# A change to a kernel

A Trainium2 kernel in raw Bass. Each change is traced through the code before it is run; then its result is given, and at the end why.

## The inputs

From the reference program:

~~~python
kernel_name = 'mk_adaln_attn_ffn_d2_seqx_r4_5018b5'
~~~

The reference program's inputs, by name, type and shape:

~~~text
x: float32 [8, 256, 256]
cond_1024: float32 [8, 256]
L0_cond_Wx: float32 [256, 1024]
L0_cond_Wh: float32 [256, 1024]
L0_cond_b: float32 [1024]
L0_attn_Wq: float32 [256, 256]
L0_attn_Wk: float32 [256, 256]
L0_attn_Wv: float32 [256, 256]
L0_attn_Wo: float32 [256, 256]
L0_cond2_Wx: float32 [256, 256]
L0_cond2_Wh: float32 [256, 256]
L0_cond2_b: float32 [256]
L0_ffn_Wm: float32 [256, 256]
L0_ffn_bm: float32 [256]
L0_ffn_expert_emb: float32 [32, 16]
L0_ffn_W1: float32 [16, 32, 128]
L0_ffn_b1: float32 [16, 128]
L0_ffn_W2: float32 [16, 128, 32]
L0_ffn_b2: float32 [16, 32]
L0_ffn_Wo: float32 [256, 256]
L0_ffn_bo: float32 [256]
L1_cond_Wx: float32 [256, 1024]
L1_cond_Wh: float32 [256, 1024]
L1_cond_b: float32 [1024]
L1_attn_Wq: float32 [256, 256]
L1_attn_bq: float32 [256]
L1_attn_Wk: float32 [256, 256]
L1_attn_bk: float32 [256]
L1_attn_Wv: float32 [256, 2048]
L1_attn_bv: float32 [2048]
L1_attn_gamma: float32 [256]
L1_attn_beta: float32 [256]
L1_cond2_W_z: float32 [256, 256]
L1_cond2_U_z: float32 [256, 256]
L1_cond2_C_z: float32 [256, 256]
L1_cond2_b_z: float32 [256]
L1_cond2_W_r: float32 [256, 256]
L1_cond2_U_r: float32 [256, 256]
L1_cond2_C_r: float32 [256, 256]
L1_cond2_b_r: float32 [256]
L1_cond2_W: float32 [256, 256]
L1_cond2_U: float32 [256, 256]
L1_cond2_C: float32 [256, 256]
L1_cond2_b: float32 [256]
L1_ffn_Wg: float32 [8, 256]
L1_ffn_routing_bias: float32 [8]
L1_ffn_W1: float32 [8, 682, 256]
L1_ffn_W2: float32 [8, 682, 256]
L1_ffn_W3: float32 [8, 256, 682]
L1_ffn_Ws1: float32 [682, 256]
L1_ffn_Ws2: float32 [682, 256]
L1_ffn_Ws3: float32 [256, 682]
~~~

## The kernel

This version passes the check below. Parts that the changes do not touch are left out, as marked.

~~~python
import math
from contextlib import ExitStack
from dataclasses import dataclass
import numpy as np
import concourse.bass as bass
from concourse import mybir
F32 = mybir.dt.float32
F16 = mybir.dt.float16
U32 = mybir.dt.uint32
ALU = mybir.AluOpType
ACT = mybir.ActivationFunctionType
AX_X = mybir.AxisListType.X
P = 128
B = 8
T = 256
D = 256
KT = D // P
C = 16
CW = C * B
HALF = CW // 2
QS = 4
QW = QS * B
NCH = T // C
LAG = 4
NI = NCH + LAG
S = 64.0
G4 = 4 * D
HD = 32
NH = D // HD
E1 = 16
EPS_Z = 1e-6
E2 = 8
EA = E2 + 1
# ... lines 34 to 47 left out
    return (routes if slot in (6, 8, 9, 10, 11, 14, 15) else attends if slot in (0, 2, 3, 4, 5, 7) else
            emits if slot == 1 else lambda i: False)
# ... lines 50 to 55 left out
def split_matmul(pe, out, w, x, start, last=False):
# ... lines 57 to 63 left out
def pipeline_one(nc, t, xs, hs1, x2d, late, qkv):
    with ExitStack() as ctx:
        def sb(name, shape, dt=F32):
            return ctx.enter_context(nc.sbuf_tensor(name, shape, dt))
        def sem(name):
            return ctx.enter_context(nc.semaphore(name))
# ... lines 70 to 125 left out
        rt = sb("rt", [P, 8, NH, E1])
        sm = sb("sm", [P, 2, NH])
        wts = sb("wts", [P, NH, E1])
# ... lines 129 to 132 left out
        acc = tile("acc", F32)
# ... lines 134 to 244 left out
        with ExitStack() as st:
            def stage(name, shape):
                return st.enter_context(nc.sbuf_tensor("st_" + name, shape, F32))
# ... lines 248 to 337 left out
        tk_hi, route, route_t, wt_hi = (sem(n) for n in ("tk_hi", "route", "route_t", "wt_hi"))
# ... lines 339 to 462 left out
        def _(pe):
            def lstm_step(i, slot):
# ... lines 465 to 468 left out
                for w, part in ((w_hi, 0), (w_lo, 0), (w_hi, 1)):
                    if part == 1:
                        pe.wait_ge(l_lo, n)
                    for ae, name in on:
                        for k in range(KT):
                            for j in range(4):
                                last = pe.matmul(gate_block(ae, j, par), lh[:, part, ae, k, u, :],
                                                 columns(w[name], k, j), start=False, stop=(part == 1 and k == KT - 1),
                                                 skip_group_check=True, tile_position=(0, j * 32))
                last.then_inc(l_pe, 1)
            def project_steps(i, slot):
                a_next = i < NCH and slot in (1, 5, 9, 13) and not (i == NCH - 1 and slot == 13)
                e_next = LAG <= i < NI and slot in (3, 6, 10, 14)
                par = (slot // QS + 1) % 2
# ... lines 483 to 493 left out
            def rnn_step(i, slot):
# ... lines 495 to 498 left out
                prev = (s - 1) % C * B
# ... lines 500 to 507 left out
                for m in range(KT):
                    for k in range(KT):
                        last = pe.matmul(g_c[:, s, m, :], w_hi["c_wh"][:, k, m * P:(m + 1) * P],
                                         c_hl[:, k, prev:prev + B], start=False, stop=(k == KT - 1),
                                         skip_group_check=True)
                last.then_inc(c_pe, 1)
            def misc(i, slot):
# ... lines 515 to 524 left out
                elif slot == 1:
                    pe.wait_ge(om_split, i - LAG + 1)
                    for m in range(KT):
                        o = z[:, m * P:(m + 1) * P]
                        pe.matmul(o, bias("f_bo", m), ones2[:, :], start=(m == 0), stop=False,
                                  skip_group_check=True)
# ... lines 531 to 542 left out
                elif slot in (6, 9):
                    r = slice(0, HALF) if slot == 6 else slice(HALF, CW)
                    pe.wait_ge(c_lo, (i - 2) * C + (C // 2 if slot == 6 else C))
                    for m in range(KT):
                        o = z[:, m * HALF:(m + 1) * HALF]
                        pe.matmul(o, bias("f_bm", m), ones2[:, 0:HALF], start=(m == 0), stop=False,
                                  skip_group_check=True)
# ... lines 550 to 564 left out
                elif slot == 15:
                    for m in range(KT):
                        for b2, wt in ((b2_hi, wt_h), (b2_lo, wt_h), (b2_hi, wt_l)):
                            last = pe.matmul(z[:, m * P:(m + 1) * P], b2[:, m * P:(m + 1) * P], wt[:, :],
                                             start=(m == 0 and b2 is b2_hi and wt is wt_h), stop=(wt is wt_l),
                                             skip_group_check=True)
# ... lines 571 to 639 left out
            def norm_var(u):
# ... lines 641 to 644 left out
                for j in range(n):
                    for k in range(KT):
                        last = pe.matmul(xy[1][:, c + j:c + j + 1], sq[u % 2][:, k, j * CW:(j + 1) * CW],
                                         mean_w[:, 0:1], start=(c + j == 0 and k == 0), stop=(k == KT - 1),
                                         skip_group_check=True)
# ... lines 650 to 657 left out
            def condition(m):
# ... lines 659 to 662 left out
                pe.matmul(o, s_gb[0:1, m * P:(m + 1) * P], s_one[0:1, :], start=(m == 0), stop=False,
                          skip_group_check=True)
                for k in range(KT):
                    last = pe.matmul(o, s_c[:, k, m * P:(m + 1) * P], s_cz[:, k, :], start=False, stop=(k == KT - 1),
                                     skip_group_check=True)
# ... lines 668 to 705 left out
        def _(act):
            def gates(i, slot):
                act.wait_ge(l_turn, i * C + slot + 1)
                act.activation(gl[:, :].rearrange("p (m b) -> p m b", b=B),
                               gt[:, :].rearrange("p (m n) -> p m n", n=32)[:, :, slot % QS * B:(slot % QS + 1) * B],
                               ACT.Tanh, scale=1.0 / (2 * S)).then_inc(l_act, 1)
# ... lines 712 to 723 left out
            def rnn_tanh(i, slot):
# ... lines 725 to 729 left out
                act.activation(c_hh[:, :, s * B:(s + 1) * B], g_c[:, s, :, :], ACT.Tanh,
                               scale=1.0 / S).then_inc(c_hi, 1)
                act.activation(c32[:, :].rearrange("p (k b) -> p k b", b=B), g_c[:, s, :, :], ACT.Tanh,
                               scale=1.0 / S).then_inc(c_32, 1)
# ... lines 734 to 745 left out
            def misc(i, slot):
# ... lines 747 to 765 left out
                if slot in (6, 9) and routes(i):
                    act.wait_ge(z_full, Z_AT[i, slot] + 1)
                    act.activation(tk_h[:, :, :], z[:, 0:KT * HALF].rearrange("p (k n) -> p k n", n=HALF), ACT.Copy,
                                   scale=1.0 / S).then_inc(tk_hi, 1)
# ... lines 770 to 777 left out
                elif slot == 15 and routes(i):
                    act.wait_ge(z_full, Z_AT[i, slot] + 1)
                    act.activation(b2s[:, :, :], z[:, 0:D].rearrange("p (k n) -> p k n", n=CW), ACT.Copy,
                                   scale=1.0 / S).then_inc(z_free, 1)
# ... lines 782 to 879 left out
        def _(dve):
# ... lines 881 to 1057 left out
            def prepare(i, slot):
# ... lines 1059 to 1069 left out
                if n == 2:
                    dve.tensor_reduce(s_bv[:, :], s_b8[:, :, :], AX_X, ALU.add).then_inc(v_sum, 1)
# ... lines 1072 to 1084 left out
            def norm_root(r):
# ... lines 1086 to 1088 left out
                dve.reciprocal(y, y).then_inc(n_root, 1)
# ... lines 1090 to 1188 left out
GM = 3
NG = NT // GM
# ... lines 1191 to 1201 left out
PJ_SCALE = (float(DK) ** -0.5 / S, 1.0 / S, 1.0 / S)
def attention_two(nc, t, hs1, attd, x2d, m12_h, m12_l, late, qkv, att_sent, m3_staged):
    with ExitStack() as ctx:
        def sb(name, shape, dt=F32):
            return ctx.enter_context(nc.sbuf_tensor(name, shape, dt))
        def sem(name):
            return ctx.enter_context(nc.semaphore(name))
# ... lines 1209 to 1225 left out
        pj_full, pj_hi, pj_lo = (sem(n) for n in ("pj_full", "pj_hi", "pj_lo"))
        sc_pe, neg_max, exp_done, t_pe, pt_hi, pt_lo, pv_pe = (
            sem(n) for n in ("sc_pe", "neg_max", "exp_done", "t_pe", "pt_hi", "pt_lo", "pv_pe"))
        r_done, att_done = sem("r_done"), sem("att_done")
        rooms = carve(qkv)
        xps = pj[:, :, :].rearrange("p s n -> p (s n)")[:, 0:D]
        rows_in, rows_out, x_tr, x_out, early, early_att = (
            sem("first_" + n) for n in ("in", "out", "tr", "x", "rinv", "att"))
        rinv0, att0 = sb("rinv0", [P, 1]), sb("att0", [P, HV])
        m_stage = [sb(f"m_stage{j}", [P, NT // 3, P]) for j in range(2)]
        m_staged = [sem(f"m_staged{j}") for j in range(2)]
        m_split = sem("m_split")
        m_set = sem("m_set")
# ... lines 1239 to 1266 left out
        def _(sp):
            rows = attd[0:B * T * D].rearrange("(b h s p j) -> b p h s j", h=NH, s=TT, p=P, j=HV)
            for b in range(B):
                if b == B - 1:
                    sp.wait_ge(early_att, 1)
                    sp.dma_start(rows[b, :, 0:1, 0, :], att0[:, :].unsqueeze(1)).then_inc(rows_out, 16)
                    sp.dma_start(rooms["x2r"], x2d[:, :, LAG * CW:(LAG + 1) * CW]).then_inc(rows_in, 16)
                    for n in range(4):
                        sp.dma_start(down_piece(hs1, n), t["m_w3"][:, GM * n:GM * (n + 1), :]).then_inc(m3_staged[n], 16)
# ... lines 1276 to 1286 left out
        def _(pe):
            def project(b, j, half):
# ... lines 1289 to 1300 left out
                else:
                    pe.matmul(o, ones2[:, 0:P], brow[:, 2 * D:3 * D], start=(half == 0), stop=False,
                              skip_group_check=True)
# ... lines 1304 to 1308 left out
            def scores(p):
# ... lines 1310 to 1312 left out
                if p >= 2:
                    pe.wait_ge(exp_done, 2 * (2 * p - 2))
# ... lines 1315 to 1325 left out
            def turn(g):
                pe.wait_ge(exp_done, 2 * (g + 1))
# ... lines 1328 to 1330 left out
                for s_ in range(TT):
                    for u in range(TT):
                        last = pe.matmul(pt[g % 2][:, u, s_ * P:(s_ + 1) * P], prob[:, g % 2, s_, u * P:(u + 1) * P],
                                         ident[:, :], is_transpose=True, start=first, stop=True,
                                         skip_group_check=True)
# ... lines 1336 to 1377 left out
        def _(act):
            def flat(a):
                return a.rearrange("p k n -> p (k n)")
            def exps(g):
# ... lines 1382 to 1387 left out
                for s_ in range(TT):
                    act.activation(prob[:, g % 2, s_, :], sc[g % 4][:, s_, :], ACT.Exp, bias=nmax[:, g % 4, s_:s_ + 1],
                                   accum_out=sums[:, b % 2, h, s_:s_ + 1]).then_inc(exp_done, 1)
            def high(g):
# ... lines 1392 to 1394 left out
                act.activation(flat(pt_h[:, g % 2]), flat(pt[g % 2][:, :, :]), ACT.Copy).then_inc(pt_hi, 1)
            def projected(b, j):
# ... lines 1397 to 1401 left out
                act.activation(flat((q_h, k_h, v_h)[j][b % 2][:, :, :]), flat(pj_bank(b, j)[:, :, :]), ACT.Copy,
                               scale=PJ_SCALE[j]).then_inc(pj_hi, 1)
# ... lines 1404 to 1415 left out
        def _(dve):
# ... lines 1417 to 1421 left out
            def row_max(g):
                dve.wait_ge(sc_pe, g // 2 + 1)
                if g >= 4:
                    dve.wait_ge(exp_done, 2 * (g - 3))
# ... lines 1426 to 1430 left out
            def inverse(b):
                dve.wait_ge(exp_done, 2 * NH * (b + 1))
                if b > 0:
                    dve.wait_ge(att_done, b)
                dve.reciprocal(rinv[:, :, :], sums[:, b % 2]).then_inc(r_done, 1)
# ... lines 1436 to 1449 left out
            for g in range(GH + 2):
# ... lines 1451 to 1465 left out
                if g == GH - NH + 2:
                    dve.wait_ge(pv_pe, GH - NH + 1)
                    dve.reciprocal(rinv0[:, :], sums[:, (B - 1) % 2, 0, 0:1]).then_inc(early, 1)
                    dve.wait_ge(early, 1)
                    dve.tensor_scalar(att0[:, :], po[:, 0, 0, :], rinv0[:, 0:1], None, ALU.mult).then_inc(early_att, 1)
            x0, gx_h, gx_l = hs1[:, :, 0:CW], rooms["gx_h"], rooms["gx_l"]
            dve.wait_ge(x_tr, 1)
            dve.tensor_tensor(x0.rearrange("p k (t b) -> p k t b", b=B),
                              xps.rearrange("p (k b t) -> p k t b", k=KT, b=B),
                              rooms["x2r"].rearrange("p k (t b) -> p k t b", b=B), ALU.add).then_inc(x_out, 1)
            dve.wait_ge(x_out, 1)
            dve.tensor_copy(gx_h, x0).then_inc(x_out, 1)
            dve.wait_ge(x_out, 2)
# ... lines 1479 to 1493 stand in the diff
    j = n % 4
    return arena[:, j // 2, (6 + 6 * (j % 2)) * CW:(12 + 6 * (j % 2)) * CW].rearrange("p (e d) -> p e d", d=D)
def tile_expert(tile):
    return min(tile // HFULL, E2)
LAST_TILE = [(e + 1) * HFULL - 1 for e in range(E2)] + [NT - 1]
DONE_AT = {LAST_TILE[e] // GM: e for e in range(EA)}
# ... lines 1500 to 1502 left out
def pipeline_two(nc, t, arena, attd, x2d, m12_h, m12_l, late, qkv, att_sent, m3_staged, out):
    with ExitStack() as ctx:
        def sb(name, shape, dt=F32):
            return ctx.enter_context(nc.sbuf_tensor(name, shape, dt))
        def sem(name):
            return ctx.enter_context(nc.semaphore(name))
        m3_h, m3_l = sb("m3_h", [P, NT, D], F16), sb("m3_l", [P, NT, D], F16)
        gx_w, gu_w, wg, vt_h, vt_l = late.gx_w, late.gu_w, late.wg, late.vt_h, late.vt_l
        rrow, ones2, ident_h, own, iota = late.rrow, late.ones2, late.ident_h, late.own, late.iota
        ident = qkv.ident
        th, a32 = (qkv.w[:, 3 * j:3 * j + 3].rearrange("p j k n -> p (j k n)").bitcast(F32)
                   .rearrange("p (u n) -> p u n", u=2) for j in range(2))
# ... lines 1515 to 1555 stand in the diff
            n = (i - 1) * NG + slot - lag
            return n if 0 <= n < NEG else None
        def scans(i):
            return i < NCH
        def summed(n):
            return n // NG * EA + sum(g < n % NG for g in DONE_AT)
# ... lines 1562 to 1568 stand in the diff
                    first = False
                w = (lambda k, m=m: gx_w[0][:, k, m * P:(m + 1) * P], lambda k, m=m: gx_w[1][:, k, m * P:(m + 1) * P])
                r = slice(half * HALF, (half + 1) * HALF)
                last = split_matmul(pe, o, w, (lambda k: gx_h[:, k, r], lambda k: gx_l[:, k, r]), False)
            return last
        def piece(n):
            tiles = slice(GM * n, GM * (n + 1))
            return down_piece(arena, n), m3_h[:, tiles, :], m3_l[:, tiles, :]
        def load_row(queue, c, b, done):
            o = c * (C * D) + b * T * D
            queue.dma_start(attr[b * C:(b + 1) * C, :],
                            attd[o:o + C * D].rearrange("(t d) -> t d", d=D)).then_inc(done, 16)
        def load_x2(queue, c, done):
            queue.dma_start(x2r[:, :, :], x2d[:, :, (c + LAG) * CW:(c + LAG + 1) * CW]).then_inc(done, 16)
        def load_piece(queue, n):
            queue.dma_start(piece(n)[0], t["m_w3"][:, GM * n:GM * (n + 1), :]).then_inc(m3_staged[n % 4], 16)
# ... lines 1585 to 1588 left out
        def turn_rows(pe):
            for k in range(KT):
                last = pe.matmul(z[:, k * P:(k + 1) * P], attr[:, k * P:(k + 1) * P], ident[:, :], is_transpose=True,
                                 start=(k == 0), stop=True, skip_group_check=True)
            return last
        def add_rows(dve, dst):
            return dve.tensor_tensor(dst.rearrange("p k (t b) -> p k t b", b=B),
                                     z[:, 0:D].rearrange("p (k b t) -> p k t b", k=KT, b=B),
                                     x2r[:, :, :].rearrange("p k (t b) -> p k t b", b=B), ALU.add)
        with ExitStack() as st:
            cleared = st.enter_context(nc.semaphore("f_cleared"))
            block = st.enter_context(nc.Block())
            @block.gpsimd
            def _(pool):
# ... lines 1603 to 1608 stand in the diff
            def _(pe):
                project_half(pe, 0)
        block = ctx.enter_context(nc.Block())
        @block.sync
        def _(sp):
# ... lines 1614 to 1618 left out
            for c in range(2, NCH):
                sp.wait_ge(x3_done, c - 1)
                load_rows(sp, c, rows_in)
                if c >= 3:
                    sp.wait_ge(out_done, c - 2)
                    sp.dma_start(out[:, :, (c - 3) * CW:(c - 2) * CW], outc[:, :, :]).then_inc(out_sent, 16)
            for c in range(NCH - 3, NCH):
                sp.wait_ge(out_done, c + 1)
                sp.dma_start(out[:, :, c * CW:(c + 1) * CW], outc[:, :, :]).then_inc(out_sent, 16)
            sp.wait_ge(out_sent, 16 * NCH)
        @block.tensor
# ... lines 1630 to 1666 stand in the diff
                n = group(i, slot, 0)
                if n is None:
                    return
                par = (i - 1) % 2
                if slot == 0:
                    pe.wait_ge(h_lo, i * C)
                if n >= 2:
                    pe.wait_ge(a_done, n - 1)
                for mat, bank in enumerate((p1[n % 2], p2[n % 2])):
                    for j in range(GM):
                        w = (lambda k: m12_h[:, mat, k, GM * slot + j, :], lambda k: m12_l[:, mat, k, GM * slot + j, :])
                        last = split_matmul(pe, bank[:, j * CW:(j + 1) * CW], w,
                                            (lambda k: g_hh[:, par, k, :], lambda k: g_hl[:, par, k, :]), j == 0,
                                            last=True)
                last.then_inc(hid_pe, 1)
            def down(i, slot):
# ... lines 1683 to 1685 left out
                pe.wait_ge(a_hi, n + 1)
                pe.wait_ge(a_lo, n + 1)
                if summed(n) > 0:
                    pe.wait_ge(po_free, summed(n))
                for j in range(GM):
                    tl = n % NG * GM + j
                    e = tile_expert(tl)
                    first, end = tl == 0 or tile_expert(tl - 1) != e, tl == LAST_TILE[e]
                    r = slice(j * CW, (j + 1) * CW)
                    half = (n // NG * EA + e) % 2
                    for x, w in ((a_h, m3_h), (a_h, m3_l), (a_l, m3_h)):
                        last = pe.matmul(po[:, half, :], x[:, n % 2, r], w[:, tl, :],
                                         start=(first and x is a_h and w is m3_h), stop=(end and x is a_l),
                                         skip_group_check=True)
                last.then_inc(w3_pe, 1)
            def misc(i, slot):
# ... lines 1702 to 1705 left out
                if slot == 0:
                    par = (i - 1) % 2
                    pe.wait_ge(h_lo, i * C)
                    pe.matmul(z[:, 0:E2], ones2[0:2, :], rrow[0:2, :], start=True, stop=False, skip_group_check=True)
                    last = split_matmul(pe, z[:, 0:E2], (lambda k: g_hh[:, par, k, :], lambda k: g_hl[:, par, k, :]),
                                        (lambda k: wg[0][:, k, :], lambda k: wg[1][:, k, :]), False, last=True)
                elif slot == 3:
                    pe.wait_ge(po_free, EA * (i - 1))
                    for k in range(KT):
                        last = pe.matmul(z[:, k * P:(k + 1) * P], acc[:, k * P:(k + 1) * P], ident[:, :],
                                         is_transpose=True, start=(k == 0), stop=True, skip_group_check=True)
# ... lines 1717 to 1719 left out
                elif slot == 8:
                    pe.wait_ge(route, NR * i)
                    last = pe.matmul(z[0:EA, 0:P], wts[:, :], ident[:, :], is_transpose=True, start=True, stop=True,
                                     skip_group_check=True)
                elif slot == 10:
                    for j in range(GM):
                        for wt in (wt_h, wt_l):
                            last = pe.matmul(z[:, j * P:(j + 1) * P], own[:, j, :], wt[:, :],
                                             start=(j == 0 and wt is wt_h), stop=(wt is wt_l), skip_group_check=True)
                last.then_inc(z_full, 1)
            for i, slot in steps():
                if scans(i):
# ... lines 1732 to 1742 stand in the diff
                if scans(i):
                    candidate(i, slot)
                if (i, slot) == (1, 2):
                    pe.wait_ge(m3_lo, 2 * NG)
                down(i, slot)
# ... lines 1748 to 1760 stand in the diff
                    return
                act.wait_ge(a_done, n + 1)
# ... lines 1763 to 1777 stand in the diff
                high(i, slot)
                if i == 0:
                    act.wait_ge(m3_staged[slot % 4], 16 * (slot // 4 + 1))
                    staged, hi, _lo = piece(slot)
# ... lines 1782 to 1791 stand in the diff
                if slot == 10 and 1 <= i <= NCH:
                    act.wait_ge(z_full, Z3_AT[i, slot] + 1)
                    if i > 1:
                        act.wait_ge(uw_done, i - 1)
                    act.activation(wb[:, :], z[:, 0:GM * CW], ACT.Copy).then_inc(z_free, 1)
        @block.gpsimd
        def _(pool):
            for i, slot in steps():
                n = group(i, slot, 1)
                if n is not None:
                    pool.wait_ge(a_hi, n + 1)
                    pool.tensor_tensor(a_l[:, n % 2, :], a32[:, n % 2, :], a_h[:, n % 2, :],
                                       ALU.subtract).then_inc(a_lo, 1)
        @block.vector
        def _(dve):
            def swiglu(i, slot):
                n = group(i, slot, 1)
                if n is None:
# ... lines 1810 to 1828 stand in the diff
                    return
                e = DONE_AT[n % NG]
                k = n // NG * EA + e
                dve.wait_ge(w3_pe, n + 1)
                if k > 0:
                    dve.wait_ge(po_free, k)
                if e == 0:
                    dve.wait_ge(route, NR * (n // NG + 1))
                    dve.tensor_scalar(acc[:, :], po[:, k % 2, :], wts[:, 0:1], None, ALU.mult).then_inc(po_free, 1)
                else:
                    dve.scalar_tensor_tensor(out=acc[:, :], in0=po[:, k % 2, :], scalar=wts[:, e:e + 1], in1=acc[:, :],
                                             op0=ALU.mult, op1=ALU.add).then_inc(po_free, 1)
            def misc(i, slot):
                if (i, slot) in Z3_AT and slot != 10:
                    dve.wait_ge(z_full, Z3_AT[i, slot] + 1)
                r = NR * (i - 1)
                routing = 1 <= i <= NCH
                if slot == 0 and routing:
                    dve.tensor_scalar(lg[:, :], z[:, 0:E2], 1.0 / S, None, ALU.mult).then_inc(z_free, 1)
                    dve.wait_ge(z_free, Z3_AT[i, slot] + 1)
                elif slot == 1 and routing:
                    dve.max(m8[:, :], lg[:, :]).then_inc(route, 1)
                    dve.wait_ge(route, r + 1)
                    dve.tensor_tensor(rt[:, 0, :], lg[:, :], m8[:, 0:1].to_broadcast([P, E2]),
# ... lines 1853 to 1856 left out
                elif slot == 2 and routing:
                    dve.wait_ge(route, r + 4)
                    dve.tensor_tensor(eq[:, :, :], iota[:, :, :], idf[:, :].unsqueeze(1).to_broadcast([P, E2, TOP2]),
                                      ALU.is_equal).then_inc(route, 1)
# ... lines 1861 to 1873 stand in the diff
                    c = i - 2
                    if c > 0:
                        dve.wait_ge(out_sent, 16 * c)
                    dve.tensor_tensor(outc[:, :, :], z[:, 0:D].rearrange("p (k n) -> p k n", n=CW), x3(c),
                                      ALU.add).then_inc(out_done, 1)
                    dve.wait_ge(out_done, c + 1)
                    dve.sem_inc(z_free, 1)
                elif (i, slot) in Z3_AT and slot == 6:
# ... lines 1882 to 1884 left out
                    dve.tensor_scalar(gx_h[:, :, :], x, 1.0, None, ALU.mult).then_inc(x3_split, 1)
                    dve.wait_ge(x3_split, 2 * i + 1)
                    dve.tensor_tensor(gx_l[:, :, :], x, gx_h[:, :, :], ALU.subtract).then_inc(x3_split, 1)
                    dve.sem_inc(z_free, 1)
                elif (i, slot) in Z3_AT and slot == 8:
                    dve.wait_ge(wt_hi, i)
# ... lines 1891 to 1909 stand in the diff
                dve.wait_ge(u_act, n + 1)
                dve.scalar_tensor_tensor(out=zm[:, :], in0=zr[:, 0:16], scalar=1.0, in1=cand[:, :], op0=ALU.add,
                                         op1=ALU.mult).then_inc(z_mix, 1)
                dve.wait_ge(z_mix, n + 1)
                dve.wait_ge(z_parts, n + 1)
                hh, hl = (g[:, i % 2, :, slot * B:(slot + 1) * B] for g in (g_hh, g_hl))
                dve.scalar_tensor_tensor(out=hh, in0=zc[:, :].rearrange(kb, b=B), scalar=-0.5,
                                         in1=zm[:, :].rearrange(kb, b=B), op0=ALU.mult, op1=ALU.add).then_inc(h_hi, 1)
                dve.scalar_tensor_tensor(out=h32[:, :], in0=zc[:, :], scalar=-0.5, in1=zm[:, :], op0=ALU.mult,
                                         op1=ALU.add).then_inc(h_new, 1)
                dve.wait_ge(h_hi, n + 1)
                dve.wait_ge(h_new, n + 1)
                dve.tensor_tensor(hl, h32[:, :].rearrange(kb, b=B), hh, ALU.subtract).then_inc(h_lo, 1)
            def m3_low(n, half):
                r = slice(half * P, (half + 1) * P)
                if half == 0:
                    dve.wait_ge(m3_hi, n + 1)
                staged, hi, lo = piece(n)
# ... lines 1928 to 1935 stand in the diff
                    misc(i, slot)
# ... lines 1937 to 1947 stand in the diff
@dataclass
class LateWeights:
    gx_w: list
    gu_w: list
    gxu_w: object
    wg: list
# ... lines 1954 to 1969 left out
def build_kernel(nc, t, out):
    x2d = nc.dram_tensor("x2_dram", (P, KT, (NI + 2) * CW), F32).ap()
    attd = nc.dram_tensor("attention_dram", ((B * T + 2 * C) * D,), F32).ap()
    with nc.sbuf_tensor("hs1", [P, KT, (NI + 1) * CW + B], F32) as hs1, ExitStack() as ctx:
        def sb(name, shape, dt=F16):
            return ctx.enter_context(nc.sbuf_tensor(name, shape, dt))
        gxu_w = sb("gxu_w", [P, 4, KT, G3])
        late = LateWeights(gx_w=[gxu_w[:, p] for p in range(2)], gu_w=[gxu_w[:, 2 + p] for p in range(2)],
# ... lines 1978 to 1986 left out
        with nc.sbuf_tensor("xs", [P, KT, (NCH + 2 * LAG + 1) * CW], F32) as xs:
            pipeline_one(nc, t, xs, hs1, x2d, late, qkv)
        m12_h, m12_l = sb("m12_h", [P, 2, KT, NT, P]), sb("m12_l", [P, 2, KT, NT, P])
        att_sent = ctx.enter_context(nc.semaphore("att_sent"))
        m3_staged = [ctx.enter_context(nc.semaphore(f"m3_staged{j}")) for j in range(4)]
        attention_two(nc, t, hs1, attd, x2d, m12_h, m12_l, late, qkv, att_sent, m3_staged)
        pipeline_two(nc, t, hs1, attd, x2d, m12_h, m12_l, late, qkv, att_sent, m3_staged, out)
def _layout(d):
    f = np.float32
    th = np.pi / 2 * np.arange(1, B + 1) / B
# ... lines 1997 to 2057 left out
~~~

## The check

Each version is built for the chip and then run in the instruction-level simulator with its race detector on. The run must end, and the outputs must be finite and agree with the reference within bounds. A version can fail by a data race, a semaphore race, a deadlock, NaN or inf, wrong values, a read of memory that it has not written, or a refusal by the build. The simulator fills memory that was never written with NaN and refuses most reads of bytes that still belong to an earlier tile. The race detector takes semaphore waits and drains, with what follows from them, as order. Queue order serves between TensorE's matmuls and transposes, except in the row-tile case below; on another engine it does not order a compute instruction's write after an earlier compute instruction's read, whatever the distance. It also counts as data races, when nothing orders them, two engines on one PSUM bank and 32-partition quadrant, reads included; two matmuls from different row tiles of one tiling mode into one bank and quadrant; and two Pool instructions in which different Q7 cores both read or both write the same 16 partitions, the cores being counted from each operand's start partition. A wait on an engine's compute instruction covers its earlier compute instructions. Most reads of SBUF or PSUM bytes last written under another tensor's name are refused, padding included.

## Change 1, to the kernel above

~~~diff
--- before.py
+++ after.py
@@ -1479,15 +1479,15 @@
             dve.tensor_tensor(gx_l, x0, gx_h, ALU.subtract).then_inc(x_out, 1)
 def carve(qkv):
     room = qkv.xn[:, :, :].rearrange("p k n -> p (k n)")
-    f16 = {"g_hh": [2, KT, CW], "g_hl": [2, KT, CW], "gx_h": [KT, CW], "gx_l": [KT, CW], "a_h": [2, GM * CW],
+    f16 = {"g_h": [2, 2, KT, CW], "gx_h": [KT, CW], "gx_l": [KT, CW], "a_h": [2, GM * CW],
            "a_l": [2, GM * CW]}
-    f32 = {"attr": [D], "x2r": [KT, CW], "outc": [KT, CW], "uu": [GM * CW], "uw": [GM * CW], "wb": [GM * CW], "acc": [D]}
+    f32 = {"attr": [D], "x2r": [KT, CW], "outc": [KT, CW], "uw": [GM * CW], "wb": [GM * CW], "acc": [D]}
     homes, taken = {}, 0
     for sizes, width in ((f16, 1), (f32, 2)):
         for n, shape in sizes.items():
             a, taken = taken, taken + math.prod(shape) * width
             ap = room[:, a:taken] if width == 1 else room[:, a:taken].bitcast(F32)
-            names = "abc"[:len(shape)]
+            names = "abcd"[:len(shape)]
             homes[n] = ap.rearrange(f"p ({' '.join(names)}) -> p {' '.join(names)}", **dict(zip(names, shape)))
     return homes
 def down_piece(arena, n):
@@ -1515,41 +1515,51 @@
         def x3(c):
             return arena[:, :, c * CW:(c + 1) * CW]
         rooms = carve(qkv)
-        g_hh, g_hl, gx_h, gx_l, attr, x2r, outc, uu, uw, wb, a_h, a_l, acc = (
-            rooms[n] for n in ("g_hh", "g_hl", "gx_h", "gx_l", "attr", "x2r", "outc", "uu", "uw", "wb", "a_h", "a_l",
-                               "acc"))
-        zr = sb("zr", [P, 32])
-        cand = sb("cand", [P, 16])
+        g_h, gx_h, gx_l, attr, x2r, outc, uw, wb, a_h, a_l, acc = (
+            rooms[n] for n in ("g_h", "gx_h", "gx_l", "attr", "x2r", "outc", "uw", "wb", "a_h", "a_l", "acc"))
+        g_hh, g_hl = g_h[:, 0], g_h[:, 1]
+        zr, zr_sum = sb("zr", [P, 32]), sb("zr_sum", [P, 32])
+        cand, cand_sum = sb("cand", [P, 16]), sb("cand_sum", [P, 16])
+        zeros = sb("zeros", [P, 6 * B])
         h32 = sb("h32", [P, 16])
         rh32 = sb("rh32", [P, 16])
-        rh_h, rh_l = sb("rh_h", [P, KT, B], F16), sb("rh_l", [P, KT, B], F16)
+        rh = sb("rh", [P, 2, KT, B], F16)
         zc, zm = sb("zc", [P, 16]), sb("zm", [P, 16])
         lg = sb("lg3", [P, E2])
         m8 = sb("m83", [P, 8])
         i8 = sb("i83", [P, 8], U32)
         idf = sb("idf3", [P, TOP2])
         eq = sb("eq", [P, E2, TOP2])
-        rt = sb("rt3", [P, 4, E2])
+        rt = sb("rt3", [P, 7, E2])
         sm = sb("sm3", [P, 3])
         wts = sb("wts3", [P, EA])
         wt_h, wt_l = sb("wt3_h", [EA, P], F16), sb("wt3_l", [EA, P], F16)
-        g_b = [ctx.enter_context(nc.psum_tensor(f"g_b{h}", [P, 8, 6, B], F32)) for h in range(2)]
+        g_b = [ctx.enter_context(nc.psum_tensor(f"g_b{h}", [P, 512], F32)) for h in range(2)]
         p1 = [ctx.enter_context(nc.psum_tensor(f"p1{h}", [P, 512], F32)) for h in range(2)]
         p2 = [ctx.enter_context(nc.psum_tensor(f"p2{h}", [P, 512], F32)) for h in range(2)]
         po = ctx.enter_context(nc.psum_tensor("po3", [P, 2, D], F32))
         z = ctx.enter_context(nc.psum_tensor("z3", [P, 512], F32))
-        zr_pe, zr_act, u_pe, u_act = (sem(n) for n in ("zr_pe", "zr_act", "u_pe", "u_act"))
+        zr_pe, zr_added, zr_act, u_pe, u_added, u_act, low_clear = (
+            sem(n) for n in ("zr_pe", "zr_added", "zr_act", "u_pe", "u_added", "u_act", "low_clear"))
         rh_hi, rh_32, rh_lo, z_parts, z_mix, h_new, h_hi, h_lo = (
             sem(n) for n in ("rh_hi", "rh_32", "rh_lo", "z_parts", "z_mix", "h_new", "h_hi3", "h_lo3"))
-        hid_pe, th_act, u_done, uw_done, a_done, a_hi, a_lo, w3_pe, po_free = (
-            sem(n) for n in ("hid_pe", "th_act", "u_done", "uw_done", "a_done", "a_hi3", "a_lo3", "w3_pe", "po_free"))
+        hid_pe, th_act, uw_done, a_done, a_hi, a_lo, w3_pe, po_free = (
+            sem(n) for n in ("hid_pe", "th_act", "uw_done", "a_done", "a_hi3", "a_lo3", "w3_pe", "po_free"))
         z_full, z_free = sem("z_full3"), sem("z_free3")
-        route, exp_done, wt_hi, wb_done = (sem(n) for n in ("route3", "exp3", "wt_hi3", "wb_done"))
+        route, tanh_done, wt_hi = (sem(n) for n in ("route3", "tanh3", "wt_hi3"))
         x3_done, x3_split, out_done = (sem(n) for n in ("x3_done", "x3_split", "out_done"))
         m3_hi, m3_lo = sem("m3_hi_done"), sem("m3_lo_done")
         rows_in, out_sent = sem("rows_in"), sem("out_sent")
         RIN = 16 * (B + 1)
-        NR = 10
+        NR = 13
+        GATES = 8 * 6 * B
+        def gates(slot, m, n):
+            o = (slot % 8 * 6 + m) * B
+            return g_b[slot // 8][:, o:o + n * B]
+        def with_low(slot, m, n):
+            main = gates(slot, m, n)
+            step = GATES - slot % 8 * 6 * B
+            return bass.AP(tensor=main.tensor, offset=main.offset, ap=[list(main.ap[0]), [step, 2], [1, n * B]])
         def steps():
             return [(i, slot) for i in range(NCH + 2) for slot in range(C if i <= NCH else 4)]
         def group(i, slot, lag):
@@ -1562,7 +1572,7 @@
         def project_half(pe, half):
             first = True
             for m in range(6):
-                o = g_b[half][:, :, m, :]
+                o = g_b[half][:, 0:GATES].rearrange("p (s m b) -> p s m b", m=6, b=B)[:, :, m, :]
                 for v in (vt_h, vt_l):
                     pe.matmul(o, ident_h[:, :], v[:, m, :].unsqueeze(1).to_broadcast([P, 8, B]), start=first,
                               stop=False, skip_group_check=True)
@@ -1603,6 +1613,7 @@
                 for tl in (g_hh, g_hl):
                     pool.memset(tl[:, 1, :, CW - B:CW], 0.0)
                 pool.memset(h32[:, :], 0.0)
+                pool.memset(zeros[:, :], 0.0)
                 pool.memset(wts[:, 0:E2], 0.0)
                 pool.memset(wts[:, E2:EA], 1.0 / S).then_inc(cleared, 1)
             @block.tensor
@@ -1630,37 +1641,35 @@
         def _(pe):
             def state_at(i, slot):
                 par, prev = (i % 2, slot - 1) if slot else ((i + 1) % 2, C - 1)
-                return (lambda g, k: g[:, par, k, prev * B:(prev + 1) * B])
+                return par, slice(prev * B, (prev + 1) * B)
             def zr_gates(i, slot):
                 n = i * C + slot
-                o, h = g_b[slot // 8], state_at(i, slot)
+                par, r = state_at(i, slot)
                 if n > 0:
                     pe.wait_ge(h_hi, n)
                 for m in range(4):
                     for k in range(KT):
-                        for w in gu_w:
-                            pe.matmul(o[:, slot % 8, m, :], w[:, k, m * P:(m + 1) * P], h(g_hh, k), start=False,
-                                      stop=False, skip_group_check=True)
+                        pe.matmul(gates(slot, m, 1), gu_w[1][:, k, m * P:(m + 1) * P], g_h[:, 0, par, k, r],
+                                  start=False, stop=False, skip_group_check=True)
                 if n > 0:
                     pe.wait_ge(h_lo, n)
+                    pe.wait_ge(low_clear, n)
                 for m in range(4):
                     for k in range(KT):
-                        last = pe.matmul(o[:, slot % 8, m, :], gu_w[0][:, k, m * P:(m + 1) * P], h(g_hl, k),
+                        last = pe.matmul(with_low(slot, m, 1), gu_w[0][:, k, m * P:(m + 1) * P], g_h[:, :, par, k, r],
                                          start=False, stop=(k == KT - 1), skip_group_check=True)
                 last.then_inc(zr_pe, 1)
             def candidate(i, slot):
                 n = i * C + slot
-                o = g_b[slot // 8]
                 pe.wait_ge(rh_hi, n + 1)
                 for m in (4, 5):
                     for k in range(KT):
-                        for w in gu_w:
-                            pe.matmul(o[:, slot % 8, m, :], w[:, k, m * P:(m + 1) * P], rh_h[:, k, :],
-                                      start=False, stop=False, skip_group_check=True)
+                        pe.matmul(gates(slot, m, 1), gu_w[1][:, k, m * P:(m + 1) * P], rh[:, 0, k, :],
+                                  start=False, stop=False, skip_group_check=True)
                 pe.wait_ge(rh_lo, n + 1)
                 for m in (4, 5):
                     for k in range(KT):
-                        last = pe.matmul(o[:, slot % 8, m, :], gu_w[0][:, k, m * P:(m + 1) * P], rh_l[:, k, :],
+                        last = pe.matmul(with_low(slot, m, 1), gu_w[0][:, k, m * P:(m + 1) * P], rh[:, :, k, :],
                                          start=False, stop=(k == KT - 1), skip_group_check=True)
                 last.then_inc(u_pe, 1)
             def hidden(i, slot):
@@ -1732,11 +1741,11 @@
                     zr_gates(i, slot)
                     if slot == 2:
                         if i > 0:
-                            pe.wait_ge(u_act, i * C)
+                            pe.wait_ge(low_clear, i * C)
                         project_half(pe, 1)
                     if slot == 12 and scans(i + 1):
                         pe.wait_ge(x3_split, 2 * (i + 1))
-                        pe.wait_ge(u_act, i * C + 8)
+                        pe.wait_ge(low_clear, i * C + 8)
                         project_half(pe, 0)
                 misc(i, slot)
                 hidden(i, slot)
@@ -1748,13 +1757,12 @@
         @block.scalar
         def _(act):
             def reset_gates(i, slot):
-                act.wait_ge(zr_pe, i * C + slot + 1)
-                act.activation(zr[:, :], g_b[slot // 8][:, slot % 8, 0:4].rearrange("p m b -> p (m b)"), ACT.Tanh,
-                               scale=0.5 / S).then_inc(zr_act, 1)
+                act.wait_ge(zr_added, i * C + slot + 1)
+                act.activation(zr[:, :], zr_sum[:, :], ACT.Tanh, scale=0.5 / S).then_inc(zr_act, 1)
             def candidate(i, slot):
-                act.wait_ge(u_pe, i * C + slot + 1)
-                act.activation(cand[:, :], g_b[slot // 8][:, slot % 8, 4:6].rearrange("p m b -> p (m b)"), ACT.Tanh,
-                               scale=1.0 / S).then_inc(u_act, 1)
+                act.wait_ge(u_added, i * C + slot + 1)
+                act.activation(cand[:, :], cand_sum[:, :], ACT.Tanh, scale=1.0 / S).then_inc(u_act, 1)
+                act.activation(g_b[slot // 8][:, GATES:GATES + 6 * B], zeros[:, :], ACT.Copy).then_inc(low_clear, 1)
             def high(i, slot):
                 n = group(i, slot, 1)
                 if n is None:
@@ -1763,15 +1771,15 @@
                 if n >= 2:
                     act.wait_ge(w3_pe, n - 1)
                 act.activation(a_h[:, n % 2, :], a32[:, n % 2, :], ACT.Copy).then_inc(a_hi, 1)
-            def half_tanh(i, slot):
+            def silu(i, slot):
                 n = group(i, slot, 0)
                 if n is None:
                     return
                 act.wait_ge(hid_pe, n + 1)
                 if n >= 2:
-                    act.wait_ge(u_done, n - 1)
-                act.activation(th[:, n % 2, :], p1[n % 2][:, 0:GM * CW], ACT.Tanh, scale=0.5 / S).then_inc(th_act, 1)
-            act.activation(cand[:, 0:1], wts[:, 0:1], ACT.Exp)
+                    act.wait_ge(a_done, n - 1)
+                act.activation(th[:, n % 2, :], p1[n % 2][:, 0:GM * CW], ACT.Silu, scale=1.0 / S).then_inc(th_act, 1)
+            act.activation(cand[:, 0:1], wts[:, 0:1], ACT.Silu)
             for i, slot in steps():
                 if scans(i):
                     reset_gates(i, slot)
@@ -1782,10 +1790,10 @@
                     act.activation(hi, staged, ACT.Copy, scale=S).then_inc(m3_hi, 1)
                 if scans(i):
                     candidate(i, slot)
-                half_tanh(i, slot)
+                silu(i, slot)
                 if slot == 1 and 1 <= i <= NCH:
                     act.wait_ge(route, NR * (i - 1) + 2)
-                    act.activation(rt[:, 1, :], rt[:, 0, :], ACT.Exp).then_inc(exp_done, 1)
+                    act.activation(rt[:, 1, :], rt[:, 0, :], ACT.Tanh, scale=0.5).then_inc(tanh_done, 1)
                 if slot == 8 and 1 <= i <= NCH:
                     act.wait_ge(z_full, Z3_AT[i, slot] + 1)
                     act.activation(wt_h[:, :], z[0:EA, 0:P], ACT.Copy, scale=S).then_inc(wt_hi, 1)
@@ -1810,19 +1818,15 @@
                     return
                 weighted = n % NG == REM
                 dve.wait_ge(th_act, n + 1)
-                if n >= 1:
-                    dve.wait_ge(a_done, n)
-                dve.scalar_tensor_tensor(out=uu[:, :], in0=th[:, n % 2, :], scalar=1.0,
-                                         in1=p1[n % 2][:, 0:GM * CW], op0=ALU.add, op1=ALU.mult).then_inc(u_done, 1)
-                dve.wait_ge(u_done, n + 1)
                 if weighted:
                     dve.wait_ge(z_free, Z3_AT[n // NG + 1, 10] + 1)
-                    dve.tensor_tensor(uw[:, :], uu[:, :], wb[:, :], ALU.mult).then_inc(uw_done, 1)
+                    dve.tensor_tensor(uw[:, :], th[:, n % 2, :], wb[:, :], ALU.mult).then_inc(uw_done, 1)
                     dve.wait_ge(uw_done, n // NG + 1)
                 if n >= 2:
                     dve.wait_ge(a_lo, n - 1)
-                dve.scalar_tensor_tensor(out=a32[:, n % 2, :], in0=(uw if weighted else uu)[:, :], scalar=0.5 / S / S,
-                                         in1=p2[n % 2][:, 0:GM * CW], op0=ALU.mult, op1=ALU.mult).then_inc(a_done, 1)
+                dve.scalar_tensor_tensor(out=a32[:, n % 2, :], in0=uw[:, :] if weighted else th[:, n % 2, :],
+                                         scalar=1.0 / S, in1=p2[n % 2][:, 0:GM * CW], op0=ALU.mult,
+                                         op1=ALU.mult).then_inc(a_done, 1)
             def add_expert(i, slot):
                 n = group(i, slot, 3)
                 if n is None or n % NG not in DONE_AT:
@@ -1861,13 +1865,19 @@
                     dve.wait_ge(route, r + 5)
                     dve.tensor_reduce(rt[:, 2, :], eq[:, :, :], AX_X, ALU.add).then_inc(route, 1)
                     dve.wait_ge(route, r + 6)
-                    dve.wait_ge(exp_done, i)
-                    dve.tensor_tensor(rt[:, 3, :], rt[:, 1, :], rt[:, 2, :], ALU.mult).then_inc(route, 1)
+                    dve.wait_ge(tanh_done, i)
+                    dve.tensor_scalar(rt[:, 4, :], rt[:, 1, :], -1.0, 1.0, ALU.mult, ALU.add).then_inc(route, 1)
+                    dve.scalar_tensor_tensor(out=rt[:, 6, :], in0=rt[:, 1, :], scalar=1.0, in1=rt[:, 2, :], op0=ALU.add,
+                                             op1=ALU.mult).then_inc(route, 1)
                     dve.wait_ge(route, r + 7)
+                    dve.reciprocal(rt[:, 5, :], rt[:, 4, :]).then_inc(route, 1)
+                    dve.wait_ge(route, r + 9)
+                    dve.tensor_tensor(rt[:, 3, :], rt[:, 6, :], rt[:, 5, :], ALU.mult).then_inc(route, 1)
+                    dve.wait_ge(route, r + 10)
                     dve.tensor_reduce(sm[:, 0:1], rt[:, 3, :], AX_X, ALU.add).then_inc(route, 1)
-                    dve.wait_ge(route, r + 8)
+                    dve.wait_ge(route, r + 11)
                     dve.reciprocal(sm[:, 1:2], sm[:, 0:1]).then_inc(route, 1)
-                    dve.wait_ge(route, r + 9)
+                    dve.wait_ge(route, r + 12)
                     dve.tensor_scalar(wts[:, 0:E2], rt[:, 3, :], sm[:, 1:2], 1.0 / S, ALU.mult,
                                       ALU.mult).then_inc(route, 1)
                 elif (i, slot) in Z3_AT and slot == 3:
@@ -1891,19 +1901,33 @@
                     dve.scalar_tensor_tensor(out=wt_l[:, :], in0=z[0:EA, 0:P], scalar=S, in1=wt_h[:, :], op0=ALU.mult,
                                              op1=ALU.subtract).then_inc(z_free, 1)
             kb = "p (k b) -> p k b"
+            def add_low(out, slot, m, n):
+                return dve.tensor_reduce(out, with_low(slot, m, n).rearrange("p u n -> p n u"), AX_X, ALU.add)
+            def reset_sum(i, slot):
+                n = i * C + slot
+                dve.wait_ge(zr_pe, n + 1)
+                if n > 0:
+                    dve.wait_ge(zr_act, n)
+                add_low(zr_sum[:, :], slot, 0, 4).then_inc(zr_added, 1)
+            def candidate_sum(i, slot):
+                n = i * C + slot
+                dve.wait_ge(u_pe, n + 1)
+                if n > 0:
+                    dve.wait_ge(u_act, n)
+                add_low(cand_sum[:, :], slot, 4, 2).then_inc(u_added, 1)
             def reset_product(i, slot):
                 n = i * C + slot
                 dve.wait_ge(zr_act, n + 1)
                 if n > 0:
                     dve.wait_ge(h_new, n)
                 r3, h3 = zr[:, 16:32].rearrange(kb, b=B), h32[:, :].rearrange(kb, b=B)
-                dve.scalar_tensor_tensor(out=rh_h[:, :, :], in0=r3, scalar=1.0, in1=h3, op0=ALU.add,
+                dve.scalar_tensor_tensor(out=rh[:, 0], in0=r3, scalar=1.0, in1=h3, op0=ALU.add,
                                          op1=ALU.mult).then_inc(rh_hi, 1)
                 dve.scalar_tensor_tensor(out=rh32[:, :].rearrange(kb, b=B), in0=r3, scalar=1.0, in1=h3,
                                          op0=ALU.add, op1=ALU.mult).then_inc(rh_32, 1)
                 dve.wait_ge(rh_hi, n + 1)
                 dve.wait_ge(rh_32, n + 1)
-                dve.tensor_tensor(rh_l[:, :, :], rh32[:, :].rearrange(kb, b=B), rh_h[:, :, :],
+                dve.tensor_tensor(rh[:, 1], rh32[:, :].rearrange(kb, b=B), rh[:, 0],
                                   ALU.subtract).then_inc(rh_lo, 1)
             def new_state(i, slot):
                 n = i * C + slot
@@ -1928,8 +1952,9 @@
                 dve.scalar_tensor_tensor(out=lo[:, :, r], in0=staged[:, :, r], scalar=S, in1=hi[:, :, r], op0=ALU.mult,
                                          op1=ALU.subtract).then_inc(m3_lo, 1)
             for i, slot in steps():
+                if scans(i):
+                    reset_sum(i, slot)
                 swiglu(i, slot)
-                add_expert(i, slot)
                 if scans(i):
                     reset_product(i, slot)
                 if slot == 0:
@@ -1937,11 +1962,13 @@
                 if scans(i):
                     dve.scalar_tensor_tensor(out=zc[:, :], in0=zr[:, 0:16], scalar=1.0, in1=h32[:, :],
                                              op0=ALU.subtract, op1=ALU.mult).then_inc(z_parts, 1)
+                add_expert(i, slot)
                 if slot != 0:
                     misc(i, slot)
                 if i == 0:
                     m3_low(slot, 0)
                 if scans(i):
+                    candidate_sum(i, slot)
                     new_state(i, slot)
                 if i == 0:
                     m3_low(slot, 1)
~~~

### Trace

1. The hunks in order.
- `carve`: `g_hh` and `g_hl` become one `g_h` [2, 2, KT, CW]; `uu` is dropped; axis names become "abcd".
- Tiles and semaphores: `zr_sum`, `cand_sum`, `zeros` and `rh` appear; `rt` grows to 7 rows. `g_b` becomes [P, 512]. `zr_added`, `u_added`, `low_clear` and `tanh_done` are new; `u_done` and `exp_done` go. `NR` is 13.
- `gates` and `with_low` address `g_b`. `project_half` views columns 0 to 383.
- The pool clears `zeros`.
- PE: the low-weight product goes to the main columns, and one product with two 8-column runs goes to main and low columns. The two `project_half` calls wait on `low_clear`.
- ACT: the tanhs read SBUF sums, and a copy of zeros into the low columns is added. Silu replaces the half tanh, and Tanh replaces Exp in routing.
- DVE: `swiglu` is shorter, routing has three more operations, `reset_sum` and `candidate_sum` are added, and `add_expert` moves.

2. Shapes and storage. `g_h[:, 0]` and `g_h[:, 1]` take the same 2*KT*CW halves each as the old two names. The cleared part `tl[:, 1, :, CW - B:CW]` goes through those views, so the state before n = 0 is written under the right name. `zeros` is written before the `cleared` increment. `cand[:, 0:1]` is only a destination of the first Silu. No new SBUF read lacks a writer.

3. Addresses in PSUM. GATES = 8*6*8 = 384. For slot 1, m 0: main starts at 48, the step is 384 - 48 = 336, and the low run starts at 384. For slot 7, m 5: main starts at 376, the step is 48, and the low run starts at 424, ending at 432. For slot 9 the same columns arise in `g_b[1]`. All lie inside the 512-column bank, and a matmul writes 16 columns. The moving operand `g_h[:, :, par, k, r]` is [P, 2, 8], which matches.

4. Do the low columns start from NaN? `project_half` begins with `start=first`, which by the Trainium skill (PSUM) clears the written-bits of the whole bank. The low columns then have clear bits, so the k = 0 product overwrites and k = 1 adds. After the ACT copy of zeros the bits stay set, since only TensorE changes them, and the next slot adds onto zero. The sums are right: main holds w_hi·h_hi + w_lo·h_hi, low holds w_hi·h_lo, and `add_low` adds them.

5. Does the second half's start flag damage live data? At slot 2 `project_half(pe, 1)` touches `g_b[1]`, after `low_clear` reaches i*C, when slots 8 to 15 of the previous chunk are finished. At slot 12 `g_b[0]` is cleared after i*C + 8. Each is covered by the clear's own increment.

6. Who else touches a `g_b` bank between those points? The sequence within one slot n is: PE `zr_gates` increments `zr_pe`; DVE `reset_sum` waits `zr_pe, n + 1`; ACT waits `zr_added`; DVE `reset_product` waits `zr_act`; PE `candidate` waits `rh_hi, n + 1`; DVE `candidate_sum` waits `u_pe, n + 1`; ACT waits `u_added`. Up to there each PSUM access of DVE is ordered against PE on both sides.

7. The last link is the new copy `act.activation(g_b[slot // 8][:, GATES:GATES + 6 * B], zeros[:, :], ACT.Copy).then_inc(low_clear, 1)`. It follows the tanh that increments `u_act`. DVE's `new_state` waits `u_act, n + 1`, then issues `z_mix` and `h_hi`. That wait covers the tanh and what came before it on ACT, but not the copy behind it.
PE's next `zr_gates` does `pe.wait_ge(h_hi, n)` and at once issues eight matmuls with `gu_w[1]` into `gates(slot, m, 1)`. Only afterwards come `pe.wait_ge(h_lo, n)` and `pe.wait_ge(low_clear, n)`.

8. By hand at i = 0. Slot 0: ACT does the candidate tanh (`u_act` = 1), then copies zeros into columns 384 to 431 of `g_b[0]` (`low_clear` = 1 at its end). DVE sees `u_act` = 1 and raises `h_hi` to 1. Slot 1: PE passes `h_hi >= 1` and writes columns 48 to 79 of `g_b[0]`, all 128 partitions. The columns are disjoint from ACT's, but bank and quadrants are the same, and the check counts that. The skill's PSUM page likewise reports a collision for a TensorE write against a ScalarE write at disjoint columns.

9. Does another wait on PE order it? `zr_gates` stands first in the PE loop body. In the previous slot PE ran `candidate` (`rh_hi`, `rh_lo`, both before `u_pe`), and `down`. `down` waits `a_hi` and `a_lo`, and at slot 0 or 1 of chunk 0 there is no group yet, since `group` subtracts one chunk. Later, too, ACT's `high` precedes ACT's `candidate` in the slot, so `a_hi` of that slot does not cover the copy. `h_hi` comes from DVE, whose last ACT-side wait is `u_act`. No path reaches the copy. A middle trip, slot 9 after slot 8, has the same pair in `g_b[1]`. Slot 8 after slot 7 is free, since the banks differ.

10. Remaining places. Routing: six increments, then 7 and 8 from the two new operations. The reciprocal waits 7 and makes 9, the product waits 9 and makes 10, then 11, 12, 13. This agrees with NR = 13. With t = tanh(x/2), (1 + t)/(1 - t) is e^x, and x is at most 0, so the divisor is at least 1.

11. `swiglu`: silu(p1/S) times p2/S matches the old 0.5/S/S form. `th` is reused after `a_done, n - 1`, and its readers `uw` and `a32` end at or before that increment. `a32` takes one PSUM input only. `zr_sum` waits `zr_act, n` and `cand_sum` waits `u_act, n` before rewriting. `zr` and `cand` are rewritten after DVE increments that follow their readers.

12. Moving `add_expert` behind the `zc` step leaves it before `misc` for slots other than 0, so slot 3's `po_free` wait is still fed. At slot 0 `misc` touches only `z` and `lg`. No cycle appears: `candidate_sum` needs `u_pe`, which PE reaches after its own `misc`.

13. Weighing: arithmetic, counts and addresses close. The ACT copy of zeros and PE's first low-weight matmuls of the next slot share a bank and quadrants with no wait between them, from slot 1 of chunk 0 on and in most later slots. The `low_clear` wait stands eight matmuls too late for the bank rule. Even where the copy usually ends in time, nothing orders the pair. The forecast is a data race report on `g_b[0]`.

Verdict before the run: it fails with a data race (chance of passing: 8 in 100).

### Result

The version failed with a data race.

~~~text
PsumBankConflict: PSUM bank conflict (core 0): PE WRITE(g_b0) and the earlier Activation WRITE(g_b0) both use PSUM bank 0, partitions 0-31, and nothing orders them: the earlier instruction is Activation instruction #2488 and engine PE is only synchronized with Activation instructions through #2487.
Prior Instruction I-67685 : ACT Activation out=[dt.float32@g_b0_set+384:[[512, 128], [1, 48]]] in=[dt.float32@zeros_set:[[48, 128], [1, 48]], 0, 1, 0] func=ActivationFunctionType.Copy  update:S[low_clear]++1
Current Instruction I-45765 :  PE Matmult wait:S[h_hi3]>=1 out=[dt.float32@g_b0_set+48:[[512, 128], [1, 8]]] in=[dt.float16@xn_set:[[8192, 128], [1, 8]], dt.float16@gxu_w_set+4608:[[6144, 128], [1, 128]]] start_tensor_calc=False stop_tensor_calc=False tile_size=(128, 128) tile_position=(0, 0) 
~~~

## Trying a fix

Steps 7 to 9 found this. Activation #2488 is the copy of `zeros` into `g_b0` column 384 that raises `low_clear`; PE, synchronized only through #2487, writes column 48 after `h_hi3` >= 1. The existing `low_clear` wait must stand before the first `gu_w[1]` matmul.

~~~diff
--- before.py
+++ after.py
@@ -1647,4 +1647,5 @@
                 par, r = state_at(i, slot)
                 if n > 0:
+                    pe.wait_ge(low_clear, n)
                     pe.wait_ge(h_hi, n)
                 for m in range(4):
@@ -1654,5 +1655,4 @@
                 if n > 0:
                     pe.wait_ge(h_lo, n)
-                    pe.wait_ge(low_clear, n)
                 for m in range(4):
                     for k in range(KT):
~~~

Every matmul of `zr_gates` now follows the previous slot's copy. The copy needs only `u_added`, which rests on the previous slot's `u_pe`, so no cycle arises. The counts of `low_clear` stay the same, and `candidate` and both `project_half` calls remain covered. The left risk is a second fault hidden so far, in the routing counts, the moved `add_expert` or the values; by the printed lines these close, so a pass is likely. Chance of passing: 86 in 100.

The patched version deadlocked.

~~~text
DeadlockException: Deadlock detected!
simulate(): machine quiescent with 20 timeline(s) still parked — deadlock:
  core 0 I-45584: parked on SemWait { wait: SyncWait { sync_type: semaphore, id: 247, ant_name: Some("out_done"), wait_mode: sem_ge_imm, wait_value: Some(1), wait_reg: None }, receive_overhead_ns: 0 }
  core 0 I-47042: parked on SemWait { wait: SyncWait { sync_type: semaphore, id: 223, ant_name: Some("low_clear"), wait_mode: sem_ge_imm, wait_value: Some(25), wait_reg: None }, receive_overhead_ns: 12 }
  core 0 I-67880: parked on SemWait { wait: SyncWait { sync_type: semaphore, id: 221, ant_name: Some("u_added"), wait_mode: sem_ge_imm, wait_value: Some(25), wait_reg: None }, receive_overhead_ns: 8 }
  core 0 I-67881: parked on DeviceAcquire { device: Engine { engine: Activation, component: WAIT_STAGE }, role: OTHER, parts: DeviceParts { mask: 65535, mode: 0 } }
[cut]
~~~

### A second try, on top of the first

The run shows the first fault gone and another, hidden by it, now reached. `low_clear` >= 25 is PE's `zr_gates` at chunk 1, slot 9; it needs the copy behind ACT's `candidate` of slot 8, parked on `u_added` >= 25. That is raised by DVE's `candidate_sum`, which stands behind `misc`, and there slot 8 waits on `wt_hi`, 1. ACT raises `wt_hi` only behind `candidate` in its own body: a cycle between ACT and DVE that `candidate_sum` brought in and step 12 missed. The message is cut, so DVE's parked wait is read from the code. A repair has to raise `wt_hi` ahead of ACT's `candidate`; its input `z_full` comes from PE's `misc`, which precedes PE's `candidate`. The slot 1 tanh serves DVE's slot 2, and DVE's `misc` skips slot 10, so neither repeats the slip.

~~~diff
--- before.py
+++ after.py
@@ -1789,4 +1789,7 @@
                     staged, hi, _lo = piece(slot)
                     act.activation(hi, staged, ACT.Copy, scale=S).then_inc(m3_hi, 1)
+                if slot == 8 and 1 <= i <= NCH:
+                    act.wait_ge(z_full, Z3_AT[i, slot] + 1)
+                    act.activation(wt_h[:, :], z[0:EA, 0:P], ACT.Copy, scale=S).then_inc(wt_hi, 1)
                 if scans(i):
                     candidate(i, slot)
@@ -1795,7 +1798,4 @@
                     act.wait_ge(route, NR * (i - 1) + 2)
                     act.activation(rt[:, 1, :], rt[:, 0, :], ACT.Tanh, scale=0.5).then_inc(tanh_done, 1)
-                if slot == 8 and 1 <= i <= NCH:
-                    act.wait_ge(z_full, Z3_AT[i, slot] + 1)
-                    act.activation(wt_h[:, :], z[0:EA, 0:P], ACT.Copy, scale=S).then_inc(wt_hi, 1)
                 if slot == 10 and 1 <= i <= NCH:
                     act.wait_ge(z_full, Z3_AT[i, slot] + 1)
~~~

ACT now raises `wt_hi` after waiting only on PE's slot 8 transpose, which needs `route` from slot 2 and, likely, the earlier release of `z`. DVE then passes `misc` and reaches `candidate_sum`, so the cycle is open. The order of ACT's and DVE's reads of `z` is unchanged. What remains is a similar cycle in left-out lines, such as slot 6, or a race or value fault in chunks not yet reached; the printed waits show none. Chance of passing: 84 in 100.

The patched version passed the check.

The pass confirms both moves together; the patched version was not run on a chip. The patch cures both faults and gives up the overlap of the zero copy with the `gu_w[1]` matmuls, also at slots 0 and 8, where the banks differ. The first try's "so no cycle arises" was false: `u_added` rests not only on `u_pe` but also on DVE getting past `misc`, and the `wt_hi` cycle stood in printed lines. Its list of what was left, the routing counts, the moved `add_expert` and the values, did not name that cycle. The second try's "has to" is too strong: placing DVE's slot 8 wait on `wt_hi` behind `candidate_sum` would open the same cycle from the other side. In the second, "behind ACT's `candidate`" should read inside it, behind its tanh. That text guessed at left-out lines for the release of `z`.

## Why change 1 failed

Two rules decide. The first is one bank and 32-partition quadrant, whatever the columns; it comes from the check and from the Trainium skill's PSUM page. Before the change, ACT's last access to `g_b` in a slot was the tanh that raised `u_act`, and `h_hi` covered it.

The second is that engines run their instructions in order, so a wait holds back every increment behind it. Before the change ACT's `candidate` waited on `u_pe`, which PE raised without needing DVE's `misc` of that slot. DVE could therefore stand at `wt_hi` while ACT went on to raise it. With `u_added`, ACT's tanh needed an answer that DVE gave only behind that wait.

A chip could be harmed by the race: that page reports `PSUM_COLLISION` for a TensorE write against a ScalarE write at disjoint columns (measured on one host), with the ScalarE write mostly dropped. Whether the two overlap in time on a chip was not tested.

The trace in hindsight. The forecast was right about the failure. Steps 7 to 9 decided it, and the result confirms them down to column 48 and `h_hi` at 1.

Step 12 is false where it says "No cycle appears". It checked `candidate_sum` against `u_pe` alone and passed over `dve.wait_ge(wt_hi, i)` ahead of it in slot 8 of chunk 1. The count 16 + 8 + 1 = 25 for `u_added` in the second message bears this out. The patched version breaks the cycle on ACT's side.

Step 10's "x is at most 0" rests on a subtraction whose operator is left out.

To carry over. When an added instruction reads or writes a PSUM bank behind the increment that other engines wait for, check that the next access of another engine to that bank and quadrant is ordered after the added one, directly or through other waits, even at disjoint columns. When an in-order engine gains a new wait on a second engine, check every wait that the second engine meets before its answer.
